# A change to a kernel

A Trainium2 kernel in raw Bass. Each change is traced through the code before it is run; then its result is given, and at the end why.

## The inputs

From the reference program:

~~~python
kernel_name = 'mk_gps_d1_gnn_r8_f167b3'
~~~

The reference program's inputs, by name, type and shape:

~~~text
x: float32 [1250, 768]
src: int32 [41250]
dst: int32 [41250]
L0_gnn_t: float32 []
L0_gnn_W1: float32 [768, 1536]
L0_gnn_b1: float32 [1536]
L0_gnn_bn_gamma: float32 [1536]
L0_gnn_bn_beta: float32 [1536]
L0_gnn_bn_mean: float32 [1536]
L0_gnn_bn_var: float32 [1536]
L0_gnn_W2: float32 [1536, 768]
L0_gnn_b2: float32 [768]
L0_mix_Wq: float32 [768, 768]
L0_mix_Wk: float32 [768, 768]
L0_mix_Wv: float32 [768, 768]
L0_mix_Wo: float32 [768, 768]
L0_mix_proj: float32 [256, 64]
L0_ffn_router_w: float32 [768, 8]
L0_ffn_router_b: float32 [8]
L0_ffn_w1: float32 [8, 768, 256]
L0_ffn_w2: float32 [8, 768, 256]
L0_ffn_w3: float32 [8, 256, 768]
~~~

## The kernel

This version passes the check below. Parts that the changes do not touch are left out, as marked.

~~~python
import concourse.bass as bass
from concourse import mybir
from contextlib import ExitStack
F32, F32R = mybir.dt.float32, mybir.dt.float32r
BF16, FP16, I32 = mybir.dt.bfloat16, mybir.dt.float16, mybir.dt.int32
ALU = mybir.AluOpType
ACT = mybir.ActivationFunctionType
X_AXIS = mybir.AxisListType.X
class Chain:
    def __init__(self, eng, sem):
        self.eng, self.sem, self.start, self.n = eng, sem, 0, 0
    def at(self, start):
        self.start, self.n = start, 0
    def __call__(self, ins):
        self.n += 1
        ins.then_inc(self.sem, 1)
        self.eng.wait_ge(self.sem, self.start + self.n)
def build(nc, x, src, dst, t, W1, b1, gamma, beta, mean, var, W2, b2, Wq, Wk, Wv, Wo, proj,
          router_w, router_b, w1, w2, w3, out):
    N, D = x.shape
    P = 125
    BLK = N // P
    PAIRS = BLK // 2
    K = D // 128
    M, DH = proj.shape
# ... lines 26 to 30 left out
    BANKS = [(0, 512), (512, 1024), (1024, N)]
    E = src.shape[0]
    ET = 324
    GT = 4
    EG = ET // GT
# ... lines 36 to 38 left out
    HALF = D // 2
    NE, _, FH = w1.shape
    FC = FH // 128
    SB = 17
    SLOTS = SB * 128
# ... lines 44 to 47 left out
    with ctx:
        def sem(name):
            return ctx.enter_context(nc.semaphore(name))
        def sems(name, n):
            return [sem(f"{name}{i}") for i in range(n)]
        ARENA = 212800
        arena = ctx.enter_context(nc.sbuf_tensor("arena", [128, ARENA], mybir.dt.uint8))
        base_off = nc.sbuf_base - ARENA
        def at(name, shape, dt, off):
            size = 2 if dt in (BF16, FP16) else 4
            for n in shape[1:]:
                size *= n
            assert off % 32 == 0 and off + size <= ARENA, (name, off, size)
            return nc.alloc_sbuf_tensor_at(name, shape, dt, offset=base_off + off)
# ... lines 62 to 72 left out
        O_X = 15360
        O_T = O_X + 60032
        O_V = O_T + 30720
        O_C = O_V + 33024
        O_W = O_C + 60064
        const = Region(0, O_X)
        ident = const("ident", [128, 128], F32)
        ones = const("ones", [128, 128], F32)
# ... lines 81 to 88 left out
        kmax = const("kmax", [128, BLK, 2], F32)
# ... lines 90 to 92 left out
        vsum = const("vsum", [128, 2, DH + 1], F32)
# ... lines 94 to 96 left out
        qmx = const("qmx", [128, 2, 2], F32)
        qbias = const("qbias", [128, 2, 2], F32)
# ... lines 99 to 105 stand in the diff
        gidx = const("gidx", [16, EG, GT], F32)
        blo = const("blo", [16, 1], F32)
# ... lines 108 to 111 left out
        limi = const("limi", [1, 32], I32)
# ... lines 113 to 121 left out
        logit = const("logit", [128, BLK, NE], F32)
        prob = const("prob", [128, BLK], F32)
# ... lines 124 to 133 left out
        idxy = const("idxy", [128, BLK], I32)
        tok = const("tok", [128, SB], I32)
# ... lines 136 to 155 left out
        V = r_v("V", [128, BLK, 2, DH + 1], F32)
        r_c = Region(O_C, O_W)
        KTh = r_c("KTh", [128, N], F32R)
        KTl = r_c("KTl", [128, N], F32R)
        QTh = r_c("QTh", [128, N], F32R)
        QTl = r_c("QTl", [128, N], F32R)
        VT = r_c("VT", [128, N], F32)
        sq = r_c("sq", [128, N], F32)
        kp = r_c("kp", [128, 2, BLK, M], F32)
        att = r_c("att", [128, BLK, 128], F32)
        r_w = Region(O_W, ARENA)
        qe = r_w("qe", [128, 2, 2, M], F32)
        qpT = r_w("qpT", [128, 2, 2, 2, P], F32)
        ctxs = r_w("ctxs", [128, 2, 2, DH + 1], F32)
        projh = r_w("projh", [128, 2 * M], F32R)
        projl = r_w("projl", [128, 2 * M], F32R)
        CT = at("CT", [128, BLK, N], F32R, O_C)
# ... lines 173 to 179 stand in the diff
        woraw = r_v("woraw", [128, K, HALF], F32)
        atth = at("atth", [128, 2, K, P], F32R, O_C + 50016)
        attl = at("attl", [128, 2, K, P], F32R, O_W)
        rtile = at("rtile", [128, 2, HALF], F32, O_W + 8192)
        r_t = Region(O_T, O_C)
# ... lines 185 to 188 left out
        r_w = Region(O_W, ARENA)
# ... lines 190 to 201 left out
        x1 = at("x1", [128, BLK, D], F32, O_T + 12288)
# ... lines 203 to 220 left out
        r_f = Region(O_T + 49152, ARENA)
# ... lines 222 to 224 left out
        w12l[1] = r_f("w12l1", [128, K, 2 * FH], F32R)
        w3h[1] = r_f("w3h1", [128, FC, D], F32R)
        w3l[1] = r_f("w3l1", [128, FC, D], F32R)
        xg = r_f("xg", [128, 2, D], F32)
        xgh = r_f("xgh", [128, 2, K, 128], F32R)
        xgl = r_f("xgl", [128, 2, K, 128], F32R)
        gate = r_f("gate", [128, FH], F32)
        hid = r_f("hid", [128, FH], F32)
# ... lines 233 to 242 stand in the diff
        res_d = nc.dram_tensor("res_scratch", (N, D), F32).ap()
        def blocks(ap):
            return ap.rearrange("(b p) d -> p b d", p=P)
        x_b, xn_b, res_b = blocks(x), blocks(xn_d), blocks(res_d)
        tok_d = nc.dram_tensor("token_of_slot", (SLOTS, 1), I32).ap()
        xn2_d = nc.dram_tensor("xn2_scratch", (N, D), F32).ap()
        y_d = nc.dram_tensor("expert_out_scratch", (SLOTS, D), BF16).ap()
        def cols_by_k(w):
            return w.rearrange("(k p) n -> p k n", p=128)
        s_x = sems("s_x", PAIRS)
# ... lines 253 to 256 left out
        s_prd = sem("s_prd")
# ... lines 258 to 265 left out
        s_xst = sems("s_xst", 2)
        s_rst = sems("s_rst", 2)
# ... lines 268 to 276 left out
        s_kl = sem("s_kl")
# ... lines 278 to 280 left out
        s_qh = sem("s_qh")
        s_ql = sem("s_ql")
        s_kd = sem("s_kd")
# ... lines 284 to 290 left out
        s_ke = sem("s_ke")
# ... lines 292 to 295 left out
        s_cx = sem("s_cx")
        s_cxs = sem("s_cxs")
        s_qdg = sem("s_qdg")
        s_qd = sem("s_qd")
# ... lines 300 to 308 left out
        s_pad = sem("s_pad")
# ... lines 310 to 315 stand in the diff
        s_ct = sem("s_ct")
# ... lines 317 to 323 left out
        s_rl = sems("s_rl", 2)
        s_ro = sem("s_ro")
        s_rs = sems("s_rs", 2)
        s_ml = sems("s_ml", 2)
# ... lines 328 to 338 left out
        s_w1r = sems("s_w1r", 2)
# ... lines 340 to 343 left out
        s_w2r = sems("s_w2r", 2)
# ... lines 345 to 349 left out
        s_r2l = sems("s_r2l", 2)
        s_r2 = sem("s_r2")
        s_r2s = sems("s_r2s", 2)
# ... lines 353 to 356 left out
        s_xn2s = sems("s_xn2s", 2)
        s_x2t = sem("s_x2t")
# ... lines 359 to 371 stand in the diff
        s_fl = sem("s_fl")
        s_f3h = sem("s_f3h")
        s_f3 = sem("s_f3")
        s_g = sems("s_g", 2)
# ... lines 376 to 383 left out
        s_hl = sem("s_hl")
# ... lines 385 to 394 stand in the diff
            for i in range(PAIRS):
# ... lines 396 to 408 left out
            with sp.Fori(0, HP) as j:
                sp.wait_ge(s_wsp, j + 1)
                for n, w in enumerate((Wk, Wv, Wq)):
                    sp.dma_start(wraw[:, n], cols_by_k(w)[:, :, bass.ds(j * 128, 128)]).then_inc(s_wl, 16)
            sp.wait_ge(s_cst, 16)
            sp.dma_start(tok_d.rearrange("(p b) o -> p (b o)", b=SB), zeros[:, 0:2 * SB].bitcast(I32)).then_inc(s_rw, 16)
            sp.dma_start(rw[:], router_w.rearrange("(k p) e -> p k e", p=128)).then_inc(s_rw, 16)
            sp.dma_start(rb[:], router_b.rearrange("(a e) -> a e", a=1)).then_inc(s_rw, 16)
            for i in range(2):
                sp.wait_ge(s_rst[i], 32 * PAIRS)
# ... lines 419 to 428 left out
            for n in range(2 * BLK):
                h, b = n // BLK, n % BLK
                if n == 1:
                    sp.wait_ge(s_wol, 1)
                    sp.dma_start(woraw[:], cols_by_k(Wo)[:, :, HALF:D]).then_inc(s_wor, 16)
                residual(n + 1, rtile, s_rl, s_rs)
                sp.wait_ge(s_ro, n + 1)
                sp.dma_start(res_b[:, b, HALF * h:HALF * h + HALF], rtile[0:P, n % 2]).then_inc(s_rs[n % 2], 16)
            for i in range(2):
                sp.wait_ge(s_xst[i], 32 * PAIRS)
# ... lines 439 to 453 left out
            for i in range(2):
                sp.wait_ge(s_rs[i], 16 * BLK)
# ... lines 456 to 461 left out
            for n in range(2 * BLK):
# ... lines 463 to 467 left out
                elif n + 1 < 2 * BLK:
                    sp.wait_ge(s_r2, n)
                    sp.dma_start(rtile2[0:P, (n + 1) % 2], res_b[:, b + 1, HALF:D]).then_inc(s_r2l[(n + 1) % 2], 16)
# ... lines 471 to 475 left out
                if n == BLK:
# ... lines 477 to 479 left out
                    sp.dma_start(x1[0:P, :, 0:HALF], res_b[:, :, 0:HALF]).then_inc(s_x1l, 16)
# ... lines 481 to 483 left out
            def load_expert(n, u, again=True):
# ... lines 485 to 487 left out
                sp.dma_start(w12raw[u][:, :, 0:FH], w1[bass.ds(e, 1)].rearrange("a (k p) h -> p (a k) h", p=128)).then_inc(s_fr[u], 16)
                sp.dma_start(w12raw[u][:, :, FH:2 * FH], w2[bass.ds(e, 1)].rearrange("a (k p) h -> p (a k) h", p=128)).then_inc(s_fr[u], 16)
                if again:
                    sp.wait_ge(s_f3, n - 1)
                sp.dma_start(w3raw[u][:], w3[bass.ds(e, 1)].rearrange("a (k p) h -> p (a k) h", p=128)).then_inc(s_f3r[u], 16)
# ... lines 493 to 498 left out
            for b in range(BLK):
                sp.wait_ge(s_fin, b + 1)
                sp.dma_start(blocks(out)[0:112, b], x1[0:112, b]).then_inc(s_out, 16)
                sp.dma_start(blocks(out)[112:P, b], x1[112:P, b]).then_inc(s_out, 16)
            sp.wait_ge(s_out, 32 * BLK)
        @block.gpsimd
        def _(pool):
            chain = Chain(pool, c_pool)
            nc.gpsimd.memset(ident[:], 0.0).then_inc(c_pool, 1)
            nc.gpsimd.memset(ones[:], 1.0).then_inc(c_pool, 1)
            nc.gpsimd.iota(iota[:], [[1, N]], base=0, channel_multiplier=0, allow_small_or_imprecise_dtypes=True).then_inc(s_cst, 1)
            nc.gpsimd.iota(gidx[:], [[1, EG], [0, GT]], base=0, channel_multiplier=0, allow_small_or_imprecise_dtypes=True).then_inc(s_cst, 1)
            nc.gpsimd.iota(blo[:], [[0, 1]], base=0, channel_multiplier=P, allow_small_or_imprecise_dtypes=True).then_inc(s_cst, 1)
            nc.gpsimd.memset(zeros[:], 0.0).then_inc(s_cst, 1)
            nc.gpsimd.iota(k128[:], [[128, SB]], base=0, channel_multiplier=0, allow_small_or_imprecise_dtypes=True).then_inc(s_cst, 1)
            nc.gpsimd.iota(upto[:], [[1, SB]], base=0, channel_multiplier=0, allow_small_or_imprecise_dtypes=True).then_inc(s_cst, 1)
            nc.gpsimd.iota(down[:], [[-1, NE]], base=NE, channel_multiplier=0, allow_small_or_imprecise_dtypes=True).then_inc(s_cst, 1)
            nc.gpsimd.iota(tokid[:], [[P, BLK]], base=0, channel_multiplier=1).then_inc(s_cst, 1)
            nc.gpsimd.memset(eps5[:], 1e-5).then_inc(s_cst, 1)
            nc.gpsimd.memset(vsum[:, :, DH:DH + 1], RATIO * EPS * BLK).then_inc(s_cst, 1)
# ... lines 519 to 554 left out
            pool.wait_ge(s_route, SLOTS_D)
            for b in range(BLK):
# ... lines 557 to 566 stand in the diff
                        pool.wait_ge(s_gt, n - 1)
                    nc.gpsimd.indirect_dma_start(out=xg[:, n % 2, :], out_offset=None, in_=xn2_d,
                                                 in_offset=bass.IndirectOffsetOnAxis(ap=tok[:, n:n + 1], axis=0)).then_inc(s_g[n % 2], 16)
            gather(0)
            for n in range(SB):
                u = n % 2
                gather(n + 1)
                pool.wait_ge(s_f3h, n + 1)
                nc.gpsimd.tensor_tensor(w3l[u][:], w3raw[u][:], w3h[u][:].bitcast(F32), ALU.subtract).then_inc(s_f3, 1)
# ... lines 576 to 585 stand in the diff
            for dup in range(2):
                act.dma_start(praw[:, :, 64 * dup:64 * dup + 64], proj.rearrange("(c p) d -> p c d", p=128)).then_inc(s_par, 16)
# ... lines 588 to 591 left out
            def deviation(h):
                act.wait_ge(s_var, PAIRS * (h + 1))
                nc.scalar.activation(stdev[0:P, PAIRS * h:PAIRS * (h + 1)], meanvar[0:P, PAIRS * h:PAIRS * (h + 1), 1],
                                     ACT.Sqrt, bias=eps5[0:P, :]).then_inc(s_sd, 1)
# ... lines 596 to 604 left out
            for b in range(BLK):
                if b == PAIRS:
                    deviation(1)
                    act.wait_ge(s_pre, BN_ROWS)
                    nc.scalar.activation(bns[:, 0, :], bank(7)[:, 3 * HC:4 * HC], ACT.Sqrt, bias=eps5[:]).then_inc(s_bnv, 1)
# ... lines 610 to 621 left out
            for i in range(2):
                act.wait_ge(s_xst[i], 32 * PAIRS)
                act.wait_ge(s_rst[i], 32 * PAIRS)
            def norm2(b):
                act.wait_ge(s_v2, b + 1)
                nc.scalar.activation(sd2[0:P, b:b + 1], mv2[0:P, b, 1:2], ACT.Sqrt, bias=eps5[0:P, :]).then_inc(s_sd2, 1)
# ... lines 628 to 635 left out
            with act.Fori(0, HP) as j:
                act.wait_ge(s_vps, 3 * j + 3)
                nc.scalar.activation(VT[:], PA[:, 0:N], ACT.Copy).then_inc(s_vt, 1)
                for n, (c0, c1) in enumerate(BANKS):
                    act.wait_ge(s_kps, 3 * j + n + 1)
                    nc.scalar.activation(KTh[:, c0:c1], PB[:, c0:c1], ACT.Copy)
                    nc.scalar.activation(sq[:, c0:c1], PB[:, c0:c1], ACT.Square).then_inc(s_kh, 1)
# ... lines 643 to 649 stand in the diff
                for n, (c0, c1) in enumerate(BANKS):
                    act.wait_ge(s_qps, 3 * j + n + 1)
                    nc.scalar.activation(QTh[:, c0:c1], PB[:, c0:c1], ACT.Copy)
                    nc.scalar.activation(sq[:, c0:c1], PB[:, c0:c1], ACT.Square).then_inc(s_qh, 1)
                    if n == 1:
                        act.wait_ge(s_stc, j + 1)
                        for a in range(2):
                            ins = nc.scalar.activation(kfac[0:P, :, a], kexp[0:P, :, a], ACT.Exp, bias=nstab[0:P, a:a + 1])
                        ins.then_inc(s_kf, 1)
                def put_attT(b):
                    act.wait_ge(s_aT, BLK * j + b + 1)
                    nc.scalar.activation(attT[:, bass.ds(j, 1), P * b:P * b + P],
                                         bank(4 + b % 2)[:, 0:P].rearrange("p (a n) -> p a n", a=1),
                                         ACT.Copy).then_inc(s_as, 1)
                for u in range(BLK):
                    act.wait_ge(s_qb, BLK * j + u + 1)
                    if u >= 2:
                        act.wait_ge(s_qt, BLK * j + u - 1)
                    for a in range(2):
# ... lines 669 to 675 stand in the diff
                    if u >= 6:
# ... lines 677 to 682 stand in the diff
                    act.wait_ge(s_ct, 3 * b + i + 1)
                    nc.scalar.activation(CT[0:P, 4 * i:4 * i + n, P * b:P * b + P],
# ... lines 685 to 695 left out
            def exponentials(c):
                if c >= K:
                    return
                u = c % 2
                act.wait_ge(s_ms, c + 1)
                if c >= 1:
                    act.wait_ge(s_ep, c)
                nc.scalar.activation(Ef[0:P], msg[0:P, u], ACT.Exp, bias=mbias[0:P, :], scale=tb[0:P, :]).then_inc(s_ex, 1)
                if c >= 2:
                    act.wait_ge(s_sum, 2 * (c - 1))
                act.wait_ge(s_ex, c + 1)
                nc.scalar.activation(parts[u][0][0:P], Ef[0:P], ACT.Copy).then_inc(s_eh, 1)
                act.wait_ge(s_mm, c + 1)
# ... lines 709 to 723 stand in the diff
                    exponentials(c + 1)
                act.wait_ge(s_ag, c + 1)
# ... lines 726 to 738 left out
            for m in range(HC):
                w1_parts(m + 1)
                act.wait_ge(s_z, m + 1)
                nc.scalar.activation(HT[:, m, :], PS[:, 1536 * (m % 2):1536 * (m % 2) + N], ACT.Relu,
                                     bias=bns[:, 2, m:m + 1], scale=bns[:, 1, m:m + 1]).then_inc(s_h, 1)
# ... lines 744 to 768 left out
            nc.scalar.activation(sume[0:P], sume[0:P], ACT.Exp).then_inc(s_se, 1)
# ... lines 770 to 790 left out
            def expert_out(n, u, i):
# ... lines 792 to 797 left out
                act.dma_start(y_d.rearrange("(b p) d -> p b d", p=128)[:, bass.ds(n, 1), :], yb[:, u:u + 1, :]).then_inc(s_ys[u], 16)
# ... lines 799 to 825 left out
        def _(dve):
# ... lines 827 to 831 left out
            def edges_to_float():
                dve.wait_ge(s_e, 96)
# ... lines 834 to 841 stand in the diff
                dve.wait_ge(s_pre, EDGE_ROWS)
                chain(nc.vector.tensor_scalar(emask[0:BLK, 0], bank(5)[0:BLK, 0:ET], blo[0:BLK], None, ALU.is_ge))
                chain(nc.vector.tensor_scalar(emask[0:BLK, 1], bank(4)[0:BLK, 0:ET], blo[0:BLK], float(P), ALU.subtract, ALU.is_lt))
                chain(nc.vector.tensor_tensor(emask[0:BLK, 0], emask[0:BLK, 0], emask[0:BLK, 1], ALU.mult))
                g = gidx[0:BLK].rearrange("p g t -> p (g t)")
                chain(nc.vector.scalar_tensor_tensor(out=emask[0:BLK, 1], in0=g, scalar=1.0, in1=emask[0:BLK, 0],
                                                     op0=ALU.add, op1=ALU.mult))
# ... lines 849 to 856 left out
                nc.vector.tensor_tensor(elim[0:BLK, 2:3], elim[0:BLK, 1:2], elim[0:BLK, 0:1], ALU.subtract).then_inc(s_prd, 1)
            def edge_limits():
# ... lines 859 to 861 left out
                nc.vector.tensor_copy(limi[0:1, 0:30], limf[0:1, 0:30]).then_inc(s_prd, 1)
            def batch_norm():
# ... lines 864 to 869 left out
                nc.vector.tensor_tensor(bns[:, 2, :], bnc[:, 4, :], bnc[:, 1, :], ALU.add).then_inc(s_prd, 1)
            def normalise(b):
# ... lines 872 to 875 left out
                nc.vector.tensor_scalar(xn[0:P, b % 2], xin[0:P, b], meanvar[0:P, b, 0:1], rstd[0:P, b:b + 1],
                                        ALU.subtract, ALU.mult).then_inc(s_xn, 1)
# ... lines 878 to 902 left out
            for a in range(2):
                chain(nc.vector.tensor_scalar(pscaled[64 * a:64 * a + 64, M * a:M * a + M], bank(6)[64 * a:64 * a + 64, 0:M],
                                              NORM, None, ALU.mult))
            chain(nc.vector.tensor_copy(projh[:], pscaled[:]))
            nc.vector.tensor_tensor(projl[:], pscaled[:], projh[:].bitcast(F32), ALU.subtract).then_inc(s_prd, 1)
            dve.wait_ge(s_prd, PROJ_D)
# ... lines 909 to 915 stand in the diff
                chain(nc.vector.tensor_scalar(logit[0:P], logit[0:P], 0.0, None, ALU.is_equal))
                chain(nc.vector.tensor_tensor(logit[0:P], logit[0:P], down[0:P].unsqueeze(1).to_broadcast(grid), ALU.mult))
                chain(nc.vector.reduce_max(best[0:P], logit[0:P], X_AXIS))
                nc.vector.tensor_tensor(onehot[0:P], logit[0:P], best[0:P].unsqueeze(2).to_broadcast(grid), ALU.is_equal).then_inc(s_route, 1)
                dve.wait_ge(s_se, 1)
                chain(nc.vector.reduce_sum(prob[0:P], sume[0:P], X_AXIS))
                chain(nc.vector.reciprocal(prob[0:P], prob[0:P]))
# ... lines 923 to 950 left out
            def stabiliser():
# ... lines 952 to 957 left out
                nc.vector.tensor_scalar(mrow[0:1, 4:5], mrow[0:1, 3:4], -1.0, SHIFT, ALU.mult, ALU.add).then_inc(s_prd, 1)
            first = chain.n
            PER = 6 + 3 * BLK
            with dve.Fori(0, HP) as j:
                chain.at(j * PER + first)
                def low_bank(low, high, ready, done, n):
                    c0, c1 = BANKS[n]
                    dve.wait_ge(ready, 3 * j + n + 1)
                    nc.vector.tensor_tensor(low[:, c0:c1], PB[:, c0:c1], high[:, c0:c1].bitcast(F32), ALU.subtract).then_inc(done, 1)
                for n in range(3):
# ... lines 968 to 974 stand in the diff
                dve.wait_ge(s_kdg, j + 1)
                nc.vector.tensor_copy(kdiag[0:P], bank(5)[0:P, 256:276].rearrange("p (b a) -> p b a", a=2)).then_inc(s_kdc, 1)
                dve.wait_ge(s_kdc, j + 1)
                chain(nc.vector.tensor_tensor(kexp[0:P], kmax[0:P], kdiag[0:P], ALU.subtract))
                dve.wait_ge(s_vtp, j + 1)
                chain(nc.vector.reduce_sum(vsum[0:P, :, 0:DH], PA[0:P, 0:1280].rearrange("p (b a d) -> p a d b", b=BLK, a=2), X_AXIS))
                chain(nc.vector.tensor_scalar(vsum[0:P, :, 0:DH], vsum[0:P, :, 0:DH], RATIO * EPS, None, ALU.mult))
# ... lines 982 to 984 left out
                nc.vector.tensor_scalar(dg[0:2, :], ident[0:2, 0:2], gmx[0:2, :], None, ALU.mult).then_inc(s_dg, 1)
                low_bank(QTl, QTh, s_qh, s_ql, 1)
                dve.wait_ge(s_stb, j + 1)
                nc.vector.tensor_scalar(nstab[0:P, :], bank(7)[0:P, 0:2], -1.0, None, ALU.mult).then_inc(s_stc, 1)
# ... lines 989 to 994 left out
                nc.vector.tensor_scalar(V[0:P, :, :, DH], kfac[0:P], RATIO, None, ALU.mult).then_inc(s_v, 1)
                low_bank(QTl, QTh, s_qh, s_ql, 2)
                dve.wait_ge(s_qdg, j + 1)
                chain(nc.vector.tensor_copy(qdiag[0:P], bank(5)[0:P, 256:276].rearrange("p (b a) -> p b a", a=2)))
                def bias(u):
                    dve.wait_ge(s_qd, BLK * j + u + 1)
# ... lines 1001 to 1004 left out
                def features(u):
# ... lines 1006 to 1008 left out
                    nc.vector.tensor_scalar(qpT[:, u % 2], bank(1 + u % 2)[:, 0:4 * P].rearrange("p (a c n) -> p a c n", a=2, c=2),
                                            EPS, RATIO, ALU.add, ALU.mult).then_inc(s_qp, 1)
                def normal(u):
# ... lines 1012 to 1014 left out
                    nc.vector.tensor_tensor(att[0:P, u, :].rearrange("p (a d) -> p a d", a=2), o[:, :, 0:DH],
                                            rden[0:P, u % 2].unsqueeze(2).to_broadcast([P, 2, DH]), ALU.mult).then_inc(s_at, 1)
                for u in range(BLK + 4):
                    if u < BLK:
                        bias(u)
                    if 2 <= u < BLK + 2:
                        features(u - 2)
                    if u >= 4:
# ... lines 1023 to 1028 stand in the diff
                    dve.wait_ge(s_pre, STAB)
                    nc.vector.tensor_copy(mbias[:], bank(7)[:, 0:1]).then_inc(s_prd, 1)
# ... lines 1031 to 1043 left out
            def exponentials(c):
                if c >= K:
                    return
                u = c % 2
                if c == 0:
                    dve.wait_ge(s_ow, 2 * BLK)
                dve.wait_ge(s_ml[u], 16 * (c // 2 + 1))
# ... lines 1051 to 1069 stand in the diff
                if c >= 1:
                    exponentials(c + 1)
# ... lines 1072 to 1101 left out
            def second_layer(n):
# ... lines 1103 to 1105 left out
                where = rtile2[0:P, n % 2] if h == 0 else x1[0:P, b, HALF:D]
                nc.vector.tensor_tensor(where, rtile2[0:P, n % 2], bank(n % 2)[0:P, 0:HALF], ALU.add).then_inc(s_r2, 1)
# ... lines 1108 to 1114 left out
            def apply_norm2(b):
# ... lines 1116 to 1120 left out
                nc.vector.tensor_scalar(xn2[0:P, b % 2], x1[0:P, b], mv2[0:P, b, 0:1], sd2[0:P, b:b + 1],
                                        ALU.subtract, ALU.mult).then_inc(s_xn2, 1)
# ... lines 1123 to 1128 left out
            for n in range(6, 2 * BLK + 2):
# ... lines 1130 to 1132 left out
                    norm2(n - BLK - 2)
                if n >= BLK + 3:
# ... lines 1135 to 1141 stand in the diff
                nc.vector.tensor_tensor(w12l[u][:], w12raw[u][:], w12h[u][:].bitcast(F32), ALU.subtract).then_inc(s_fl, 1)
            def rows_parts(n, u):
# ... lines 1144 to 1148 left out
            def expert_gate(n):
                dve.wait_ge(s_sg, n + 1)
                nc.vector.tensor_tensor(hid[:], gate[:], bank(2)[:, FH:2 * FH], ALU.mult).then_inc(s_hd, 1)
# ... lines 1152 to 1164 left out
            with dve.Fori(0, SB // 2) as i:
                for u in range(2):
# ... lines 1167 to 1174 stand in the diff
            pe.wait_ge(s_cst, 16)
            for b in range(BLK):
# ... lines 1177 to 1184 left out
                if b == 1:
                    pe.wait_ge(s_prd, EDGE_F)
# ... lines 1187 to 1192 left out
                if b == 3:
                    pe.wait_ge(s_prd, EDGE_MM)
# ... lines 1195 to 1199 left out
                if b == 6:
                    pe.wait_ge(s_prd, EDGE_EL)
                    pe.wait_ge(s_prd, BN_D)
# ... lines 1203 to 1212 left out
            pe.wait_ge(s_prd, PROJ_D)
            def project(j, n, where, done, i):
                c0, c1 = BANKS[i]
                for k in range(K):
                    for w, xt in ((wh, XTh), (wh, XTl), (wl, XTh)):
                        ins = nc.tensor.matmul(where[:, c0:c1], w[:, n, k, :], xt[:, k, c0:c1],
# ... lines 1219 to 1240 stand in the diff
                    for a in range(2):
                        for c in range(2):
# ... lines 1243 to 1245 left out
                def attend(u):
                    pe.wait_ge(s_qp, BLK * j + u + 1)
                    if u >= 2:
                        pe.wait_ge(s_at, BLK * j + u - 1)
                    if u == 0:
                        pe.wait_ge(s_cxs, j + 1)
                    for a in range(2):
                        for c in range(2):
                            ins = nc.tensor.matmul(bank(3 * (u % 2))[0:P, 65 * a:65 * a + 65], qpT[:, u % 2, a, c, :], ctxs[:, a, c, :], start=(c == 0), stop=(c == 1))
                    ins.then_inc(s_o, 1)
                def turn_att(b):
                    pe.wait_ge(s_at, BLK * j + b + 1)
                    if b == 1:
                        pe.wait_ge(s_qb, BLK * j + 1)
# ... lines 1260 to 1272 stand in the diff
                for i in range(3):
                    project(j, 0, PB, s_kps, i)
                pe.wait_ge(s_vt, j + 1)
                for b in range(BLK):
# ... lines 1277 to 1288 stand in the diff
                nc.tensor.transpose(bank(6)[0:2, 0:P], km[0:P, :], ident[0:P, 0:P]).then_inc(s_kmT, 1)
                project(j, 2, PB, s_qps, 1)
                pe.wait_ge(s_dg, j + 1)
                nc.tensor.matmul(bank(7)[0:P, 0:2], ones[0:2, 0:P], dg[0:2, :], start=True, stop=True).then_inc(s_stb, 1)
                pe.wait_ge(s_kdc, j + 1)
# ... lines 1294 to 1307 stand in the diff
                    project(j + 1, 1, PA, s_vps, 1)
# ... lines 1309 to 1317 left out
                project(0, 1, PA, s_vps, i)
# ... lines 1319 to 1324 stand in the diff
                if n == 2:
                    pe.wait_ge(s_prd, MROW_D)
                    nc.tensor.matmul(bank(7)[:, 0:1], ones[0:1, :], mrow[0:1, 4:5], start=True, stop=True).then_inc(s_pre, 1)
# ... lines 1328 to 1332 left out
                for k in range(K):
                    for q, w in ((atth, woh), (atth, wol), (attl, woh)):
                        ins = nc.tensor.matmul(bank(n % 2)[0:P, 0:HALF], q[:, n % 2, k, :], w[:, k, :],
# ... lines 1336 to 1342 stand in the diff
            def turn_counts(b):
                pe.wait_ge(s_cr, b + 1)
# ... lines 1345 to 1351 left out
            for b in range(BLK):
                if b >= 2:
                    pe.wait_ge(s_cr, b - 1)
                counts = PS[0:P, 1536 * (b % 2):1536 * (b % 2) + 1536]
                for c in range(3):
                    nc.tensor.matmul(counts[:, 512 * c:512 * c + 512], zeros[:, 0:P], zeros[:], start=True, stop=False, skip_group_check=True)
# ... lines 1358 to 1366 stand in the diff
                    ins = nc.tensor.matmul(counts[:, 512 * c:512 * c + 2], zeros[:, 0:P], zeros[:, 0:2], start=False, stop=True,
# ... lines 1368 to 1418 left out
            def router(b):
                pe.wait_ge(s_x2s, b + 1)
                where = bank(4)[0:P, NE * b:NE * b + NE]
                for k in range(K):
                    nc.tensor.matmul(where, xn2T[:, b % 2, k, :], rw[:, k, :], start=(k == 0), stop=False)
                nc.tensor.matmul(where, ones[0:1, 0:P], rb[:], start=False, stop=True).then_inc(s_lg, 1)
# ... lines 1425 to 1439 left out
            nc.tensor.matmul(bank(6)[0:P, 0:BLK * NE], ones[0:P, 0:P], hot, start=True, stop=True).then_inc(s_rk, 1)
            def turn_rows(n, u, i):
                pe.wait_ge(s_g[u], i * 16 + 16)
# ... lines 1443 to 1512 left out
~~~

## The check

Each version is built for the chip and then run in the instruction-level simulator with its race detector on. The run must end, and the outputs must be finite and agree with the reference within bounds. A version can fail by a data race, a semaphore race, a deadlock, NaN or inf, wrong values, a read of memory that it has not written, or a refusal by the build. The simulator fills memory that was never written with NaN and refuses most reads of bytes that still belong to an earlier tile.

## Change 1, to the kernel above

~~~diff
--- before.py
+++ after.py
@@ -99,7 +99,7 @@
         rden = const("rden", [128, 2, 2], F32)
         qdiag = const("qdiag", [128, BLK, 2], F32)
         tri = const("tri", [128, 128], F32)
-        dcol = const("dcol", [128, ET], F32)
+        dneg = const("dneg", [128, ET], F32)
         scol = const("scol", [128, ET], F32)
         iota = const("iota", [128, N], FP16)
         zeros = const("zeros", [128, 512], BF16)
@@ -173,7 +173,8 @@
         crow = at("crow", [128, 2, N], F32, O_C + 50016)
         r_w = Region(O_W, ARENA)
         ohs = r_w("ohs", [128, GT, N], BF16)
-        ohd = r_w("ohd", [128, GT, 128], BF16)
+        ohd = r_w("ohd", [128, GT, P], BF16)
+        dist = r_w("dist", [128, GT, P], BF16)
         r_v = Region(O_V, O_V + 3 * 9216)
         woh = r_v("woh", [128, K, HALF], F32R)
         wol = r_v("wol", [128, K, HALF], F32R)
@@ -233,10 +234,11 @@
         hidh = r_f("hidh", [128, FC, 128], F32R)
         hidl = r_f("hidl", [128, FC, 128], F32R)
         yb = r_f("yb", [128, 2, D], BF16)
-        yg = r_f("yg", [128, 2, D], BF16)
+        yg = at("yg", [128, BLK, D], BF16, O_T + 49152)
         PS = ctx.enter_context(nc.psum_tensor("PS", [128, 4096], F32))
         PA = PS[:, 0:1536]
         PB = PS[:, 1536:3072]
+        KBANK = (6, 7, 3, 4)
         def bank(i):
             return PS[:, 512 * i:512 * (i + 1)]
         xn_d = nc.dram_tensor("xn_scratch", (N, D), F32).ap()
@@ -310,6 +312,8 @@
         s_e = sem("s_e")
         s_bnv = sem("s_bnv")
         s_oh = sems("s_oh", 2)
+        s_od = sems("s_od", 2)
+        s_ab = sem("s_ab")
         s_ohf = sems("s_ohf", 2)
         s_cn = sem("s_cn")
         s_cr = sem("s_cr")
@@ -359,13 +363,11 @@
         s_x2s = sem("s_x2s")
         s_rw = sem("s_rw")
         s_lg = sem("s_lg")
-        s_lgs = sem("s_lgs")
         s_se = sem("s_se")
         s_route = sem("s_route")
         SHIFTED, ONE_HOT, EXPERTS, SLOTS_D = range(1, 5)
         s_rk = sem("s_rk")
         s_ts = sem("s_ts")
-        s_tl = sem("s_tl")
         s_fr = sems("s_fr", 2)
         s_f3r = sems("s_f3r", 2)
         s_fh = sem("s_fh")
@@ -385,10 +387,11 @@
         s_y = sem("s_y")
         s_yb = sem("s_yb")
         s_ys = sems("s_ys", 2)
-        s_yg = sems("s_yg", 2)
         s_fin = sem("s_fin")
         def turn_limits(eng):
             return [0] + [eng.value_load(limi[0:1, BLK + b:BLK + b + 1], min_val=b + 1, max_val=(b + 1) * EG) for b in range(BLK)]
+        def turn_offsets(eng):
+            return [eng.value_load(limi[0:1, 2 * BLK + b:2 * BLK + b + 1], min_val=-b * EG, max_val=EG) for b in range(BLK)]
         block = ctx.enter_context(nc.Block())
         @block.sync
         def _(sp):
@@ -557,10 +560,10 @@
                 nc.gpsimd.indirect_dma_start(out=tok_d, out_offset=bass.IndirectOffsetOnAxis(ap=idxt[0:P, b:b + 1], axis=0),
                                              in_=tokid[0:P, b:b + 1], in_offset=None).then_inc(s_ts, 16)
             pool.wait_ge(s_ts, 16 * BLK)
-            pool.dma_start(tok[:], tok_d.rearrange("(p b) o -> p (b o)", b=SB)).then_inc(s_tl, 16)
+            pool.dma_start(tok[:], tok_d.rearrange("(p b) o -> p (b o)", b=SB)).then_inc(s_ts, 16)
             for i in range(2):
                 pool.wait_ge(s_xn2s[i], 16 * PAIRS)
-            pool.wait_ge(s_tl, 16)
+            pool.wait_ge(s_ts, 16 * BLK + 16)
             def gather(n):
                 if n < SB:
                     if n >= 2:
@@ -576,10 +579,8 @@
             for i in range(2):
                 pool.wait_ge(s_ys[i], 16 * (SB // 2 + 2 - i))
             for b in range(BLK):
-                if b >= 2:
-                    pool.wait_ge(s_fin, b - 1)
-                nc.gpsimd.indirect_dma_start(out=yg[0:P, b % 2, :], out_offset=None, in_=y_d,
-                                             in_offset=bass.IndirectOffsetOnAxis(ap=idxy[0:P, b:b + 1], axis=0)).then_inc(s_yg[b % 2], 16)
+                nc.gpsimd.indirect_dma_start(out=yg[0:P, b, :], out_offset=None, in_=y_d,
+                                             in_offset=bass.IndirectOffsetOnAxis(ap=idxy[0:P, b:b + 1], axis=0)).then_inc(s_g[b // PAIRS], 16)
         @block.scalar
         def _(act):
             act.dma_start(b2row[0:P, :], b2.rearrange("(a n) -> a n", a=1).to_broadcast([P, D])).then_inc(s_par, 16)
@@ -643,7 +644,7 @@
                 for b in range(BLK):
                     act.wait_ge(s_kb, BLK * j + b + 1)
                     for a in range(2):
-                        ins = nc.scalar.activation(kp[0:P, a, b, :], bank(6 + b % 2)[0:P, M * a:M * a + M], ACT.Exp,
+                        ins = nc.scalar.activation(kp[0:P, a, b, :], bank(KBANK[b % 4])[0:P, M * a:M * a + M], ACT.Exp,
                                                    bias=kneg[0:P, b, a:a + 1])
                     ins.then_inc(s_ke, 1)
                 act.wait_ge(s_kdg, j + 1)
@@ -669,7 +670,7 @@
                         ins = nc.scalar.activation(qe[0:P, u % 2, a, :], bank(6 + u % 2)[0:P, M * a:M * a + M],
                                                    ACT.Exp, bias=qbias[0:P, u % 2, a:a + 1])
                     ins.then_inc(s_qe, 1)
-                    if u == 1:
+                    if u == 3:
                         act.wait_ge(s_cx, j + 1)
                         nc.scalar.activation(ctxs[:], bank(3)[:, 0:260].rearrange("p (a c d) -> p a c d", a=2, c=2),
                                              ACT.Copy).then_inc(s_cxs, 1)
@@ -677,6 +678,8 @@
                         put_attT(u - 6)
                 for b in range(BLK - 6, BLK):
                     put_attT(b)
+            turns = turn_limits(nc.scalar)
+            offsets = turn_offsets(nc.scalar)
             def put_counts(b):
                 for i in range(3):
                     n = min(4, BLK - 4 * i)
@@ -709,15 +712,29 @@
                 nc.scalar.activation(parts[u][2][0:P], msg[0:P, u], ACT.Copy).then_inc(s_mh, 1)
             act.wait_ge(s_prd, STAB_D)
             act.wait_ge(s_ow, 2 * BLK)
-            exponentials(0)
-            exponentials(1)
-            for b in range(BLK):
+            for i in range(2):
+                act.wait_ge(s_rs[i], 16 * BLK)
+            def store_counts(b):
                 act.wait_ge(s_cn, b + 1)
                 if b >= 2:
                     act.wait_ge(s_ct, 3 * (b - 1))
                 nc.scalar.activation(crow[0:P, b % 2, :], PS[0:P, 1536 * (b % 2):1536 * (b % 2) + N], ACT.Copy).then_inc(s_cr, 1)
+            for b in range(BLK):
+                if b in (3, 4):
+                    exponentials(b - 3)
+                with act.Fori(turns[b], turns[b + 1]) as n:
+                    g = nc.s_assert_within(n + offsets[b], 0, EG - 1, skip_runtime_bounds_check_because="turns map to groups first .. end - 1 of the block, all within the list")
+                    for h in range(2):
+                        u0, u1 = GT // 2 * h, GT // 2 * (h + 1)
+                        act.wait_ge(s_ohf[h], n + 1)
+                        for u in range(u0, u1):
+                            ins = nc.scalar.activation(dist[:, u, :], iota[:, P * b:P * b + P], ACT.Abs, bias=dneg[:, bass.ds(g * GT + u, 1)])
+                        ins.then_inc(s_ab, 1)
+                        act.wait_ge(s_ab, n * 2 + h + 1)
+                        nc.scalar.activation(ohd[:, u0:u1, :], dist[:, u0:u1, :], ACT.Relu, bias=ones[:, 0:1], scale=-1.0).then_inc(s_od[h], 1)
                 if b >= 1:
                     put_counts(b - 1)
+                store_counts(b)
             put_counts(BLK - 1)
             for c in range(K):
                 if c >= 1:
@@ -834,8 +851,8 @@
                 nc.vector.tensor_copy(edf[0:ER], edi[0:ER]).then_inc(s_prd, 1)
             def edge_columns():
                 dve.wait_ge(s_pre, EDGE_COLS)
-                for i in range(2):
-                    nc.vector.tensor_copy((dcol, scol)[i][:], bank(4 + i)[:, 0:ET]).then_inc(s_prd, 1)
+                nc.vector.tensor_scalar(dneg[:], bank(4)[:, 0:ET], -1.0, None, ALU.mult).then_inc(s_prd, 1)
+                nc.vector.tensor_copy(scol[:], bank(5)[:, 0:ET]).then_inc(s_prd, 1)
                 nc.vector.tensor_reduce(tmm[0:ER, 0, :], edf[0:ER, 0], X_AXIS, ALU.min).then_inc(s_prd, 1)
                 nc.vector.tensor_reduce(tmm[0:ER, 1, :], edf[0:ER, 0], X_AXIS, ALU.max).then_inc(s_prd, 1)
             def edge_ranges():
@@ -909,7 +926,6 @@
             nc.vector.reduce_max(gmax[:], XTh[:].bitcast(F32).rearrange("p k n -> p (k n)"), X_AXIS).then_inc(s_prd, 1)
             def route():
                 grid = [P, BLK, NE]
-                dve.wait_ge(s_lgs, 1)
                 chain(nc.vector.reduce_max(best[0:P], logit[0:P], X_AXIS))
                 chain(nc.vector.tensor_tensor(logit[0:P], logit[0:P], best[0:P].unsqueeze(2).to_broadcast(grid), ALU.subtract))
                 nc.vector.tensor_copy(sume[0:P], logit[0:P]).then_inc(s_route, 1)
@@ -968,7 +984,7 @@
                     low_bank(KTl, KTh, s_kh, s_kl, n)
                 for u in range(BLK):
                     dve.wait_ge(s_kd, BLK * j + u + 1)
-                    chain(nc.vector.reduce_max(kmax[0:P, u], bank(6 + u % 2)[0:P, :].rearrange("p (a m) -> p a m", a=2), X_AXIS))
+                    chain(nc.vector.reduce_max(kmax[0:P, u], bank(KBANK[u % 4])[0:P, :].rearrange("p (a m) -> p a m", a=2), X_AXIS))
                     nc.vector.tensor_scalar(kneg[0:P, u], kmax[0:P, u], -1.0, None, ALU.mult).then_inc(s_kb, 1)
                 chain(nc.vector.reduce_max(km[0:P], kmax[0:P].rearrange("p b a -> p a b"), X_AXIS))
                 nc.vector.sem_inc(s_ksum, 1)
@@ -1023,6 +1039,8 @@
                         normal(u - 4)
                 assert chain.n == PER, (chain.n, PER)
             chain.at(first + HP * PER)
+            turns = turn_limits(nc.vector)
+            offsets = turn_offsets(nc.vector)
             stabiliser()
             for n in range(2 * BLK + 2):
                 if n == 4:
@@ -1051,19 +1069,16 @@
                 nc.vector.tensor_scalar(msg[0:P, u], msg[0:P, u], 0.0, 1e-7, ALU.max, ALU.add).then_inc(s_ms, 1)
                 dve.wait_ge(s_ex, c + 1)
                 nc.vector.tensor_tensor(msg[0:P, u], Ef[0:P], msg[0:P, u], ALU.mult).then_inc(s_mm, 1)
-            exponentials(0)
-            exponentials(1)
             for i in range(2):
                 dve.wait_ge(s_rs[i], 16 * BLK)
-            turns = turn_limits(nc.vector)
-            offsets = [nc.vector.value_load(limi[0:1, 2 * BLK + b:2 * BLK + b + 1], min_val=-b * EG, max_val=EG) for b in range(BLK)]
             for b in range(BLK):
+                if b in (3, 4):
+                    exponentials(b - 3)
                 with dve.Fori(turns[b], turns[b + 1]) as n:
                     g = nc.s_assert_within(n + offsets[b], 0, EG - 1, skip_runtime_bounds_check_because="turns map to groups first .. end - 1 of the block, all within the list")
                     for h in range(2):
                         dve.wait_ge(s_ohf[h], n + 1)
                         for u in range(GT // 2 * h, GT // 2 * (h + 1)):
-                            nc.vector.tensor_scalar(ohd[:, u, 0:P], iota[:, P * b:P * b + P], dcol[:, bass.ds(g * GT + u, 1)], None, ALU.is_equal)
                             ins = nc.vector.tensor_scalar(ohs[:, u, :], iota[:], scol[:, bass.ds(g * GT + u, 1)], None, ALU.is_equal)
                         ins.then_inc(s_oh[h], 1)
             for c in range(K):
@@ -1135,7 +1150,7 @@
                     apply_norm2(n - BLK - 3)
             apply_norm2(BLK - 1)
             dve.wait_ge(s_lg, BLK)
-            nc.vector.tensor_copy(logit[0:P], bank(4)[0:P, 0:NE * BLK].rearrange("p (b e) -> p b e", b=BLK)).then_inc(s_lgs, 1)
+            chain(nc.vector.tensor_copy(logit[0:P], bank(4)[0:P, 0:NE * BLK].rearrange("p (b e) -> p b e", b=BLK)))
             route()
             def expert_parts(n, u):
                 dve.wait_ge(s_fh, n + 1)
@@ -1167,8 +1182,8 @@
                     expert_turn(i * 2 + u, u, i)
             expert_turn(SB - 1, 0, SB // 2, last=True)
             for b in range(BLK):
-                dve.wait_ge(s_yg[b % 2], 16 * (b // 2 + 1))
-                nc.vector.scalar_tensor_tensor(out=x1[0:P, b], in0=yg[0:P, b % 2], scalar=prob[0:P, b:b + 1], in1=x1[0:P, b],
+                dve.wait_ge(s_g[b // PAIRS], 16 * (len(range(b // PAIRS, SB, 2)) + PAIRS))
+                nc.vector.scalar_tensor_tensor(out=x1[0:P, b], in0=yg[0:P, b], scalar=prob[0:P, b:b + 1], in1=x1[0:P, b],
                                                op0=ALU.mult, op1=ALU.add).then_inc(s_fin, 1)
         @block.tensor
         def _(pe):
@@ -1219,22 +1234,21 @@
                                                start=(k == 0 and w is wh and xt is XTh), stop=(k == K - 1 and w is wl))
                 ins.then_inc(done, 1)
             def head_pair(j, last):
-                def dash(u, th, tl):
+                def dash(u, th, tl, where):
                     for q, w in ((th, projh), (th, projl), (tl, projh)):
-                        ins = nc.tensor.matmul(bank(6 + u % 2)[0:P, :], q[:, P * u:P * u + P], w[:],
+                        ins = nc.tensor.matmul(bank(where)[0:P, :], q[:, P * u:P * u + P], w[:],
                                                start=(q is th and w is projh), stop=(q is tl))
                     return ins
                 def diag():
                     for b in range(BLK):
                         ins = nc.tensor.matmul(bank(5)[0:P, 256 + 2 * b:258 + 2 * b], sq[:, P * b:P * b + P], ind[:], start=True, stop=True)
                     return ins
-                def context(a):
-                    for c in range(2):
-                        g = 2 * a + c
-                        for b in range(BLK):
-                            nc.tensor.matmul(bank(3)[:, 65 * g:65 * g + 65], kp[0:P, a, b, 128 * c:128 * c + 128], V[0:P, b, a, :],
-                                             start=(b == 0), stop=False)
-                        ins = nc.tensor.matmul(bank(3)[:, 65 * g:65 * g + 65], ones[0:P, :], vsum[0:P, a, :], start=False, stop=True)
+                def context(a, c):
+                    g = 2 * a + c
+                    for b in range(BLK):
+                        nc.tensor.matmul(bank(3)[:, 65 * g:65 * g + 65], kp[0:P, a, b, 128 * c:128 * c + 128], V[0:P, b, a, :],
+                                         start=(b == 0), stop=False)
+                    ins = nc.tensor.matmul(bank(3)[:, 65 * g:65 * g + 65], ones[0:P, :], vsum[0:P, a, :], start=False, stop=True)
                     return ins
                 def turn(u):
                     pe.wait_ge(s_qe, BLK * j + u + 1)
@@ -1260,13 +1274,13 @@
                     if b >= 2:
                         pe.wait_ge(s_as, BLK * j + b - 1)
                     nc.tensor.transpose(bank(4 + b % 2)[:, 0:P], att[0:P, b, :], ident[0:P, 0:P]).then_inc(s_aT, 1)
-                def step(u):
+                def step(u, attends=True):
                     if u < BLK:
                         pe.wait_ge(s_qe, BLK * j + u - 1)
-                        dash(u, QTh, QTl).then_inc(s_qd, 1)
+                        dash(u, QTh, QTl, 6 + u % 2).then_inc(s_qd, 1)
                     if u - 2 < BLK:
                         turn(u - 2)
-                    if 0 <= u - 3 < BLK:
+                    if attends and 0 <= u - 3 < BLK:
                         attend(u - 3)
                     if u >= 5:
                         turn_att(u - 5)
@@ -1277,12 +1291,13 @@
                     ins = nc.tensor.transpose(PA[0:P, 128 * b:128 * b + 128], VT[:, P * b:P * b + P], ident[:])
                 ins.then_inc(s_vtp, 1)
                 for u in range(BLK):
-                    if u % 4 == 0:
-                        pe.wait_ge(s_kl, 3 * j + u // 4 + 1)
-                    if u >= 2:
-                        pe.wait_ge(s_ke, BLK * j + u - 1)
-                    dash(u, KTh, KTl).then_inc(s_kd, 1)
+                    if u in (0, 3, 8):
+                        pe.wait_ge(s_kl, 3 * j + (u + 5) // 4)
+                    if u >= 4:
+                        pe.wait_ge(s_ke, BLK * j + u - 3)
+                    dash(u, KTh, KTl, KBANK[u % 4]).then_inc(s_kd, 1)
                 diag().then_inc(s_kdg, 1)
+                pe.wait_ge(s_ke, BLK * j + BLK - 2)
                 project(j, 2, PB, s_qps, 0)
                 pe.wait_ge(s_ksum, j + 1)
                 pe.wait_ge(s_ke, BLK * j + BLK)
@@ -1294,14 +1309,19 @@
                 project(j, 2, PB, s_qps, 2)
                 pe.wait_ge(s_stc, j + 1)
                 pe.wait_ge(s_ql, 3 * j + 1)
-                dash(0, QTh, QTl).then_inc(s_qd, 1)
-                dash(1, QTh, QTl).then_inc(s_qd, 1)
+                dash(0, QTh, QTl, 6).then_inc(s_qd, 1)
+                dash(1, QTh, QTl, 7).then_inc(s_qd, 1)
                 pe.wait_ge(s_v, j + 1)
-                context(0)
+                context(0, 0)
                 pe.wait_ge(s_ql, 3 * j + 3)
                 diag().then_inc(s_qdg, 1)
-                context(1).then_inc(s_cx, 1)
-                for u in range(2, BLK + 3):
+                context(0, 1)
+                step(2)
+                context(1, 0)
+                step(3, attends=False)
+                context(1, 1).then_inc(s_cx, 1)
+                attend(0)
+                for u in range(4, BLK + 3):
                     step(u)
                 if not last:
                     pe.wait_ge(s_wok, j + 2)
@@ -1319,6 +1339,7 @@
             with pe.Fori(0, HP - 1) as j:
                 head_pair(j, last=False)
             head_pair(HP - 1, last=True)
+            turns = turn_limits(nc.tensor)
             pe.wait_ge(s_prd, GMAX_D)
             nc.tensor.transpose(bank(7)[0:1, 0:128], gmax[:], ident[:]).then_inc(s_pre, 1)
             for n in range(2 * BLK):
@@ -1336,7 +1357,6 @@
                                                start=(k == 0 and q is atth and w is woh), stop=(k == K - 1 and q is attl))
                 ins.then_inc(s_ow, 1)
             pe.wait_ge(s_ro, 2 * BLK)
-            turns = turn_limits(nc.tensor)
             pe.wait_ge(s_prd, STAB_D)
             for u in range(2):
                 pe.sem_inc(s_ohf[u], 1)
@@ -1358,9 +1378,10 @@
                 with pe.Fori(turns[b], turns[b + 1]) as n:
                     for h in range(2):
                         pe.wait_ge(s_oh[h], n + 1)
+                        pe.wait_ge(s_od[h], n + 1)
                         for u in range(GT // 2 * h, GT // 2 * (h + 1)):
                             for c0, c1 in BANKS:
-                                ins = nc.tensor.matmul(counts[:, c0:c1], ohd[:, u, 0:P], ohs[:, u, c0:c1], start=False, stop=False,
+                                ins = nc.tensor.matmul(counts[:, c0:c1], ohd[:, u, :], ohs[:, u, c0:c1], start=False, stop=False,
                                                        skip_group_check=True)
                         ins.then_inc(s_ohf[h], 1)
                 for c in range(3):
~~~

### Trace

1. The diff in order.
 - const: `dcol` becomes `dneg`, same shape.
 - O_W area: `ohd` [128,4,125], new `dist`. `yg` becomes ten blocks at O_T+49152.
 - `KBANK` (6,7,3,4); new `s_od`, `s_ab`; `s_lgs`, `s_tl`, `s_yg` removed; `turn_offsets` helper.
 - Pool: `s_ts` takes the `tok` load; final gathers lose their `s_fin` wait and count on `s_g`.
 - ACT: K exps by `KBANK`, `ctxs` copy at u==3, limits loaded, `ohd` built by Abs and Relu, exponentials moved to b=3,4, `store_counts` after `put_counts`.
 - DVE: `dneg`, `kmax` by `KBANK`, exponentials moved, `logit` copy chained, new `s_g` waits.
 - PE: `dash` takes a bank, context is split, limits are loaded early, and `s_od` is waited.

2. Shapes. `kdiag` covers 20 columns, so BLK=10 and N=1250. Three 9216-byte slots give K=6, D=768. At O_W: `ohs` 10000 bytes (to 10016), `ohd` 1000 (to 11040 after padding), `dist` ends at 12040. The region holds 212800-199200=13600. It fits.

3. Does the new area hit live data? `rtile` spans O_W+8192..11264, so `ohd` and `dist` touch it. ACT now has `act.wait_ge(s_rs[i], 16 * BLK)`: 20 stores, ten per semaphore, 160 each. It also has `s_ow` at 20, so `attl` and `projh/projl` are no longer read. DVE lost the `s_ow` wait inside exponentials(0) ahead of its `ohs` writes. PE releases `s_ohf` only after `s_ro` 20, and the residual adds behind that consume the completed output matmuls. The overlap is ordered.

4. `ohd` arithmetic. `dneg` is -dst from bank 4. Abs(iota-dst) is 0, 1 or more; iota reaches 1249, exact in fp16. bf16 rounding never brings a distance of 2 or more below 2. Relu(1-dist) gives 1 at 0 and 0 at any other integer distance. A pad of -1 at iota 0 gives 1, hence 0. The pad value itself is in left-out lines. An integer pad outside 0..1249 is safe. The Trainium skill states that ACTIVATE computes func(scale*in+bias) with [P,1] pointer operands, so these forms suit ScalarE.

5. Turn semaphores. At n=0,h=0 ACT waits `s_ohf[0]`>=1, met by PE's initial `sem_inc`. Two Abs run, the second raises `s_ab` to 1, and the wait is 0*2+0+1=1. h=1 gives 2. At n=7,h=1 the wait is 16, after 16 increments. Relu raises `s_od[h]`, and PE waits n+1 on both `s_oh[h]` and `s_od[h]`. Is `dist` rewritten too early? Its next Abs waits `s_ohf[h]`>=n+2, which follows PE's use of the Relu result. Closed. The last turn follows the same counts, since n is global across blocks.

6. Limits. ACT reads `limi[20+b]`; `edge_limits` copies 0:30. ACT and PE read after the head loop. DVE raised `s_prd` for `limi` in the setup, waited `PROJ_D`, and only then fed the head loop. The calling line of `edge_limits` is left out, but its PE stage (EDGE_EL, b==6) precedes `PROJ_D`. The ordering is transitive.

7. Counts order on ACT. b=0: loop, store(0). b=1: loop, put(0), store(1). put(0) needs `turn_counts(0)`, which needs `s_cr`>=1, already given by store(0). At b=9: put(8) needs `s_cr`>=9, given by store(8). store(9) needs `s_ct`>=24, turn(7). PE at block b needs `s_cr`>=b-1, from store(b-2). Final put(9) follows store(9). No cycle, if PE places each turn behind the next block's loop.

8. Exponentials at b=3,4. ACT exponentials(0) waits `s_ms` from DVE, also at b=3; DVE waits `s_ex` from ACT. Both have finished block 2's loop and neither has entered block 3's. exponentials(1) likewise. The later pairs, c+1 for c>=1, match on both engines.

9. K banks. Does `dash(2)` overwrite PB's bank 3 before its readers end? At u=0 PE waits `s_kl`>=3j+1, and that low part itself waits `s_kh`, after both ACT reads. At u=3 it waits (8//4)=2 for bank 4, at u=8 (13//4)=3; columns 375..1000 need two parts, 1000.. needs the third. Reuse at u=4 waits `s_ke`>=10j+1, at u=9 10j+6: the same bank's last exp. Q's `project(...,0)` into bank 3 waits 10j+8, covering u=6. Bank 4 (u=7) is covered too, and `s_ke` 10 precedes the next project. No collision remains.

10. Context split. Groups g=0..3 run whole in bank 3, disjoint columns. The Trainium skill states that a start clears bits, not data, so finished groups keep their sums. Between them are dash on 6/7 and turns on 1/2. ACT at u=2 needs `s_qd` 3 and turn(0), both in step(2); at u=3 step(3) supplies them, then it waits `s_cx`, raised after step(3). PE attend(0) waits `s_qp` 1 (DVE at u=2) and `s_cxs`. Step(4) waits `s_qe` 3, already met; attend(1) overwrites bank 3 only after the `ctxs` copy. At step(12), turn(10) is skipped and attend(9) and turn_att(7) run as before. No cycle.

11. `s_ts`: ten scatters give 160, waited, then the load gives 176, waited. `s_lgs`: the chained copy still waits for its completion before `reduce_max`. Both close.

12. `yg` is 15360 bytes from O_T+49152, exactly where `r_f` starts, so it covers odd-expert weight buffers in left-out lines. Could they be live? Pool waits `s_ys` for all expert stores, and those follow n=15's matmuls, which follow its weight splits. `x1` ends at O_T+43008. `xg`, `yb` and the prefetch for n=16 (u=0) lie elsewhere as far as printed names show.

13. `s_g` totals: even gathers 9, odd 8. DVE waits 16*(9+5)=224 and 16*(8+5)=208, all five gathers of each half complete. The Trainium skill warns about two DMAs in flight sharing a semaphore when a partial count is awaited; here the full total is. PE's last wait, 144, was met before `s_ys` allowed the new increments.

14. Semaphores: three added, four removed. `ohd[:, u, :]` at 250-byte steps is element aligned.

15. Nothing traced fails. The riskiest access is the K `dash` into banks 3 and 4 under the projection, closed by `pe.wait_ge(s_kl, 3 * j + (u + 5) // 4)` and `pe.wait_ge(s_ke, BLK * j + BLK - 2)`. What remains is left-out lines: the pad value and the buffers under `yg`. The forecast is a pass.

Verdict before the run: it passes the check (chance of passing: 80 in 100).

### Result

The version passed the check.

## Why change 1 passed

A near version failed with a data race:

~~~text
PsumBankConflict: PSUM bank conflict (core 0): PE WRITE(PS) and the earlier DVE READ(PS) both use PSUM bank 5, partitions 0-31, and nothing orders them: the earlier instruction is DVE instruction #138 and engine PE is only synchronized with DVE instructions through #137.
Prior Instruction I-2803 : DVE TensorTensor wait:S[s_qh]>=R[DVE_tmp_2675] out=[dt.float32r@QTl_127_set+1024:[[1250, 128], [1, 226]]] in=[dt.float32@PS_set+2560:[[4096, 128], [1, 226]], dt.float32@QTh_126_set+1024:[[1250, 128], [1, 226]]] op=AluOpType.subtract  update:S[s_ql]++1
[cut]
~~~

From that version to this one:

~~~diff
--- before.py
+++ after.py
@@ -1313,9 +1313,8 @@
                 dash(1, QTh, QTl, 7).then_inc(s_qd, 1)
                 pe.wait_ge(s_v, j + 1)
-                pe.wait_ge(s_qh, 3 * j + 3)
+                context(0, 0)
+                pe.wait_ge(s_ql, 3 * j + 3)
                 diag().then_inc(s_qdg, 1)
-                context(0, 0)
                 context(0, 1)
-                pe.wait_ge(s_ql, 3 * j + 3)
                 step(2)
                 context(1, 0)
~~~

The easiest place to break is the second `diag()` of `head_pair`. It writes `bank(5)[0:P, 256 + 2 * b:258 + 2 * b]`, while DVE's `low_bank(QTl, QTh, s_qh, s_ql, 2)` reads `PB` columns 1024 to 1249, which are bank 5 columns 0 to 225. The bytes are disjoint but the bank is the same. The line `pe.wait_ge(s_ql, 3 * j + 3)` just before `diag()` makes PE wait for that read.

The near version waited only `pe.wait_ge(s_qh, 3 * j + 3)` there and put the `s_ql` wait after `diag()`, `context(0, 0)` and `context(0, 1)`. `s_qh` shows that ACT has finished with the bank; DVE starts on that same signal. The message names I-2803, the DVE subtract that waits on `s_qh`, reads `PS` from 2560 and raises `s_ql`. The PE side is cut, but between the `s_v` wait and the late `s_ql` wait PE issues only `diag()`, which writes bank 5, and two contexts, which write bank 3, so `diag()` is the writer. "Synchronized through #137" fits `s_v`, raised by the `V` scaling directly before that subtract.

`context(0, 0)` may come before the wait: it writes bank 3, whose DVE reader is covered by `pe.wait_ge(s_ql, 3 * j + 1)`.

The deciding rule is ordering by bank and quadrant, not by address. The message applies it, and the Trainium skill's PSUM page states that disjoint columns of one bank still collide on the chip.

The trace in hindsight. The forecast was right. One phrase of step 9 is loose: columns 375 to 499, the block of u=3, lie in the first low part, and the wait for the second part at u=3 is needed for bank 4, as the step also says. Step 9 settled the new K banks, and step 10 the split context, `s_cx` and `s_cxs`.

The main gap is in step 10: between the context groups it lists only "dash on 6/7 and turns on 1/2". The Q `diag()` into bank 5 and the `s_ql` wait before it were never tested, and step 15 named the K `dash` as the riskiest access instead.

Steps 4, 6, 7 and 12 rested partly on left-out lines: the pad value, the call of `edge_limits`, the place of `turn_counts`, and the buffers under `yg`. The pass settles these for the simulator's run only.

To carry over. When PE work is reordered around a PSUM bank that two engines evacuate, check that the wait before the next write to that bank covers the last reader, here DVE's `s_ql` and not ACT's `s_qh`, even if the columns are disjoint.
